# A change to a kernel

A Trainium2 kernel in Tile for eight cores. Each change is traced through the code before it is run; then its result is given, and at the end why.

## The inputs

From the reference program:

~~~python
kernel_name = 'mk_sandwich_d1_jaxref_r4_623ace'
~~~

The reference program's inputs, by name, type and shape, before any split over the cores:

~~~text
L0_attn_x: bfloat16 [2, 2048, 256]
L0_attn_ln1_g: bfloat16 [256]
L0_attn_ln1_b: bfloat16 [256]
L0_attn_ln2_g: bfloat16 [256]
L0_attn_ln2_b: bfloat16 [256]
L0_attn_time_decay: bfloat16 [256]
L0_attn_time_first: bfloat16 [256]
L0_attn_time_mix_k: bfloat16 [256]
L0_attn_time_mix_v: bfloat16 [256]
L0_attn_time_mix_r: bfloat16 [256]
L0_attn_att_Wk: bfloat16 [256, 256]
L0_attn_att_Wv: bfloat16 [256, 256]
L0_attn_att_Wr: bfloat16 [256, 256]
L0_attn_att_Wo: bfloat16 [256, 256]
L0_attn_cm_k: bfloat16 [256]
L0_attn_cm_r: bfloat16 [256]
L0_attn_ffn_Wk: bfloat16 [1024, 256]
L0_attn_ffn_Wr: bfloat16 [256, 256]
L0_attn_ffn_Wv: bfloat16 [256, 1024]
L0_ffn_ln1_g: bfloat16 [256]
L0_ffn_ln1_b: bfloat16 [256]
L0_ffn_ln2_g: bfloat16 [256]
L0_ffn_ln2_b: bfloat16 [256]
L0_ffn_Wq: bfloat16 [256, 256]
L0_ffn_Wk: bfloat16 [256, 256]
L0_ffn_Wv: bfloat16 [256, 256]
L0_ffn_Wo: bfloat16 [256, 256]
L0_ffn_Wg: bfloat16 [256, 8]
L0_ffn_W1: bfloat16 [8, 256, 1024]
L0_ffn_b1: bfloat16 [8, 1024]
L0_ffn_W2: bfloat16 [8, 1024, 256]
L0_ffn_b2: bfloat16 [8, 256]
~~~

## The kernel

This version passes the check below. Parts that the changes do not touch are left out, as marked.

~~~python
import contextlib
import math
import ml_dtypes
import numpy as np
from concourse import bass, mybir
F = mybir.dt.float32
HB = mybir.dt.bfloat16
FH = mybir.dt.float16
AF = mybir.ActivationFunctionType
ALU = mybir.AluOpType
AX = mybir.AxisListType
PSUM = bass.MemoryType.PSUM
EPS = 1e-5
GAMMA = 3.4
L_LO, L_HI = 1e-28, 1e30
NEG = -1e38
LS, LS_LN = 2.0 ** -40, -40 * math.log(2.0)
def input_shard_spec():
    return {}
def _tables():
    tab = np.zeros((8, 26), np.float32)
    for pid in range(8):
        b, r = divmod(pid, 4)
        for R in range(8):
# ... lines 25 to 32 left out
def kernel(tc, ins, outs):
    nc = tc.nc
    out = outs[0]
    A = lambda n: ins["L0_attn_" + n]
    B = lambda n: ins["L0_ffn_" + n]
    ALL = [list(range(8))]
    V, S, G, T, SY = nc.vector, nc.scalar, nc.gpsimd, nc.tensor, nc.sync
# ... lines 40 to 49 left out
    with tc.tile_pool(name="cp", bufs=1) as cp, contextlib.ExitStack() as _stk:
        astk = contextlib.ExitStack()
        ap = astk.enter_context(tc.tile_pool(name="ap", bufs=1))
        xf = A("x")[:, :, :].rearrange("b t c -> (b t) c")
        def wload(name, src, eng, rows, pool=cp):
            t = pool.tile([128, rows // 128, src.shape[1]], HB, name=name)
            eng.dma_start(out=t[:], in_=src[:, :].rearrange("(n p) c -> p n c", p=128))
            return t
        identb = cp.tile([128, 128], HB, name="identb")
        S.dma_start(out=identb[:], in_=c_eyeb[:, :])
# ... lines 60 to 63 left out
        xo = cp.tile([128, 4, 256], HB, name="xo")
        xh = cp.tile([2, 256], HB, name="xh")
        SY.dma_start(out=xo[:], in_=xf[bass.ds(pid * 512, 512), :].rearrange("(n p) c -> p n c", p=128))
        ph = (pid * 512 + 4095) & 4095
        ph2 = (pid * 512 + 4094) & 4095
        SY.dma_start(out=xh[0:1, :], in_=xf[bass.ds(ph, 1), :])
        SY.dma_start(out=xh[1:2, :], in_=xf[bass.ds(ph2, 1), :])
        tab = cp.tile([128, 26], F, name="tab")
        perm = cp.tile([2, 2], HB, name="perm")
        SY.dma_start(out=perm[:], in_=c_perm[:, :])
        SY.dma_start(out=tab[:], in_=c_tab[bass.ds(pid, 1), :].to_broadcast([128, 26]))
        prow = cp.tile([7, 256], HB, name="prow")
        prow2 = cp.tile([8, 256], HB, name="prow2")
# ... lines 77 to 84 left out
        iota = ap.tile([128, 513], F, name="iota")
        SY.dma_start(out=iota[:], in_=c_iota[:, :].to_broadcast([128, 513]))
# ... lines 87 to 90 left out
        ind8t = cp.tile([128, 8], HB, name="ind8t")
        SY.dma_start(out=ind8t[:], in_=c_ind8[:, :])
# ... lines 93 to 95 left out
        wo = wload("wo", B("Wo"), SY, 256)
        wg = wload("wg", B("Wg"), SY, 256)
        b1r = cp.tile([64, 128], HB, name="b1r")
        SY.dma_start(out=b1r[:], in_=B("b1")[:, :].rearrange("e (n f) -> (e n) f", f=128))
        b2t = cp.tile([8, 256], HB, name="b2t")
        SY.dma_start(out=b2t[:], in_=B("b2")[:, :])
        y = cp.tile([128, 4, 256], F, name="y")
        z0 = cp.tile([128, 4, 256], F, name="z0")
        hmask, hneg = tab[:, 24:25], tab[:, 25:26]
        def bn(pool, src, n, P=128, tag=""):
            mv = pool.tile([P, n, 2], F, name="mv" + tag)
            for i in range(n):
                st = pool.tile([P, 6], F, name="st" + tag, bufs=4)
                V.bn_stats(st[:], src(i))
                V.bn_aggr(mv[:, i, :], st[:])
            return mv
        def rstd(pool, mv, n, scale, bias, P=128, tag=""):
            r = pool.tile([P, n], F, name="rs" + tag)
            S.activation(r[:], mv[:, :, 1], AF.Ln, scale=scale, bias=bcol(bias)[:P, :])
            S.activation(r[:], r[:], AF.Exp, scale=-0.5)
            return r
        bc = {}
        def bcol(v):
            if v not in bc:
                t = cp.tile([128, 1], F, name="bc%d" % len(bc))
                V.memset(t[:], v)
                bc[v] = t
            return bc[v]
# ... lines 124 to 130 left out
        onesb = cp.tile([128, 128], HB, name="onesb")
        V.memset(onesb[:], 1.0)
        Kt = cp.tile([128, 8, 512], FH, name="Kt")
        Qt = cp.tile([128, 8, 512], FH, name="Qt")
        wz = ap.tile([128, 512], HB, name="wz")
        V.memset(wz[:], 0.0)
        Va = cp.tile([128, 8, 4, 2, 32], FH, name="Va")
# ... lines 138 to 142 left out
        with astk, tc.tile_pool(name="aps", bufs=1, space=PSUM) as pp:
            def tp():
                return pp.tile([128, 2, 512], FH, name="tp", bufs=2)
            def mm():
                return pp.tile([128, 512], F, name="mm", bufs=4)
            identh = cp.tile([128, 128], FH, name="identh")
# ... lines 149 to 154 left out
            def parts(mvx, sx, n, P, tag):
                nm = ap.tile([P, n], F, name="nm" + tag)
                V.scalar_tensor_tensor(nm[:], mvx[:, :, 0], -1.0, sx[:], op0=ALU.mult, op1=ALU.mult)
                res = []
                for q, src in enumerate((sx, nm)):
                    hb = ap.tile([P, n], HB, name="hb%d%s" % (q, tag))
                    lo = ap.tile([P, n], F, name="lo%d%s" % (q, tag))
                    V.tensor_copy(hb[:], src[:])
                    V.tensor_sub(lo[:], src[:], hb[:])
                    res += [src, lo]
                return res
            pk = parts(mv, s2, 4, 128, "a")
            pkh = parts(mvh, s2h, 1, 2, "h")
            dg = ap.tile([128, 4, 4, 128], HB, name="dg")
# ... lines 169 to 171 left out
            dgh = ap.tile([2, 4, 2], HB, name="dgh")
            for q in range(4):
                V.tensor_scalar(dgh[:, q, :], perm[:], pkh[q][:, 0:1], None, op0=ALU.mult)
            ptp = pp.tile([128, 2, 16], HB, name="sm", bufs=1)
            for ct in range(2):
                T.transpose(ptp[:, ct, 0:7], prow[:, ct * 128:(ct + 1) * 128], identb[:7, :7])
            pT = cp.tile([128, 2, 16], F, name="pT")
            pT2 = cp.tile([128, 2, 8], F, name="pT2")
            V.tensor_copy(pT[:, :, 0:7], ptp[:, :, 0:7])
            par = lambda i, ct: pT[:, ct, i:i + 1] if i < 7 else pT2[:, ct, i - 7:i - 6]
            wdec = cp.tile([128, 2], F, name="wdec")
# ... lines 183 to 185 left out
            uc = cp.tile([128, 2], F, name="uc")
            V.tensor_scalar(uc[:], pT[:, :, 6], C1, None, op0=ALU.add)
            zps = [mm(), mm()]
            zph = pp.tile([128, 2, 2], F, name="sm", bufs=1)
# ... lines 190 to 197 left out
            iw = ap.tile([128, 2, 513], F, name="iw")
            for ot in range(2):
                S.activation(iw[:, ot], iota[:], AF.Copy, scale=wdec[:, ot:ot + 1])
            def wT(dst_fn, src, nrow, ncol):
                for ct in range(ncol):
                    for r0 in range(0, nrow, 4):
                        n = min(4, nrow - r0)
                        t = pp.tile([128, 512], HB, name="tw", bufs=2, tag="tp")
                        for r in range(n):
                            T.transpose(t[:, r * 128:(r + 1) * 128], src[:, r0 + r, ct * 128:(ct + 1) * 128], identb[:])
                        dst_fn(ct, r0 * 128, n * 128, t)
            wT3 = ap.tile([128, 3, 2, 256], HB, name="wT3")
            for j, wr_ in enumerate((wk_r, wv_r, wr_r)):
                wT(lambda ct, o, n, t, j=j: S.copy(wT3[:, j, ct, :], t[:, :256]), wr_, 2, 2)
            xaT = ap.tile([128, 2, 514], F, name="xaT")
# ... lines 213 to 217 left out
            df = ap.tile([128, 2, 513], F, name="df")
            x32 = ap.tile([128, 2, 2, 513], F, name="x32")
            xhi = ap.tile([128, 3, 2, 513], FH, name="xhi")
            xlo = ap.tile([128, 2, 2, 513], FH, name="xlo")
# ... lines 222 to 228 left out
            kS = ap.tile([128, 2, 513], F, name="kS")
            vS = ap.tile([128, 2, 513], F, name="vS")
            er = ap.tile([128, 2, 513], F, name="er")
            psh = pp.tile([128, 6], F, name="sm", bufs=1)
# ... lines 233 to 256 left out
            wps = pp.tile([128, 512], F, name="wps", bufs=1)
            for _ in range(30):
                T.matmul(wps[:], lhsT=wz[:, 0:128], rhs=wz[:], start=True, stop=True)
            st = ap.tile([128, 3, 2, 513], F, name="st")
# ... lines 261 to 267 left out
            e1 = ap.tile([128, 2, 511], F, name="e1")
            e2 = ap.tile([128, 2, 511], F, name="e2")
            e2v = ap.tile([128, 2, 511], F, name="e2v")
# ... lines 271 to 281 left out
            sm = ap.tile([128, 3, 2], F, name="smr")
            V.tensor_copy(sm[:], st[:, :, :, 512])
            sall = ap.tile([128, 8, 3, 2], F, name="sall")
            with tc.collective(replica_groups=ALL, shared_outs=[sall[:]], sems=1) as cc:
                cc.remote_dma_broadcast_einops(sall[:].rearrange("p r s o -> p r (s o)"), sm[:].rearrange("p s o -> p (s o)"),
                                               remote_sem=cc.sems[0], repeat="R p f -> S p R f")
                cc.wait_inc(cc.sems[0], 16, acquire=[sall[:]])
            m1 = ap.tile([128, 2, 513], F, name="m1")
            E2 = ap.tile([128, 2, 513], F, name="E2")
# ... lines 291 to 302 left out
            cw = ap.tile([128, 2, 8], F, name="cw")
            for ot in range(2):
                V.scalar_tensor_tensor(cw[:, ot, :], tab[:, 0:8], wdec[:, ot:ot + 1], tab[:, 16:24], op0=ALU.mult, op1=ALU.add)
            pall = ap.tile([128, 2, 8], F, name="pall")
            V.tensor_add(pall[:], cw[:], sall[:, :, 2, :].rearrange("p r o -> p o r"))
            pm = ap.tile([128, 2], F, name="pm")
# ... lines 309 to 315 left out
            ab = ap.tile([128, 2, 2], F, name="ab")
            V.tensor_mul(pall[:], pall[:], tab[:, 8:16].unsqueeze(1).to_broadcast([128, 2, 8]))
            for s_ in range(2):
                abx = ap.tile([128, 2, 8], F, name="abx", bufs=2)
                V.tensor_mul(abx[:], pall[:], sall[:, :, s_, :].rearrange("p r o -> p o r"))
                V.reduce_sum(ab[:, s_, :], abx[:], axis=AX.X)
            rw = ap.tile([128, 2, 513], FH, name="rw")
# ... lines 323 to 329 left out
            ptp2 = pp.tile([128, 2, 8], HB, name="sm", bufs=1)
# ... lines 331 to 334 left out
            b1p = pp.tile([128, 64], HB, name="tw", bufs=2, tag="tp")
            T.transpose(b1p[:], b1r[:], identb[:64, :64])
            b1T = cp.tile([128, 64], F, name="b1T")
            V.tensor_copy(b1T[:], b1p[:])
            woT = ap.tile([128, 2, 256], HB, name="woT")
            wT(lambda ct, o, n, t: S.copy(woT[:, ct, o:o + n], t[:, :n]), wo_r, 2, 2)
            fkT = ap.tile([128, 2, 1024], HB, name="fkT")
            wT(lambda ct, o, n, t: S.mul(fkT[:, ct, o:o + n], t[:, :n], 0.0625), fk_r, 8, 2)
            frT = ap.tile([128, 2, 256], HB, name="frT")
            wT(lambda ct, o, n, t: S.copy(frT[:, ct, o:o + n], t[:, :n]), fr_r, 2, 2)
            fvT = ap.tile([128, 8, 256], HB, name="fvT")
            c256 = ap.tile([128, 1], F, name="c256")
# ... lines 347 to 349 left out
            x0h = ap.tile([2, 256], F, name="x0h")
            nm1 = ap.tile([128, 4], F, name="nm1")
            nm1h = ap.tile([2, 1], F, name="nm1h")
# ... lines 353 to 356 left out
            x0b = ap.tile([128, 2, 4, 256], FH, name="x0b")
# ... lines 358 to 361 left out
            x1h = ap.tile([1, 256], F, name="x1h")
# ... lines 363 to 378 left out
            nm2 = ap.tile([128, 4], F, name="nm2")
            V.scalar_tensor_tensor(nm2[:], mv2[:, :, 0], -1.0, t2[:], op0=ALU.mult, op1=ALU.mult)
            z2 = ap.tile([128, 4, 256], FH, name="zz")
            z2h = ap.tile([1, 256], FH, name="z2h")
# ... lines 383 to 390 left out
            xcT = ap.tile([128, 2, 513], FH, name="xcT")
            zt = tp()
            zth = pp.tile([128, 2, 2], FH, name="sm", bufs=1)
# ... lines 394 to 404 left out
            df2 = ap.tile([128, 2, 512], FH, name="df2")
            xk2 = ap.tile([128, 2, 512], FH, name="xk2")
            xr2 = ap.tile([128, 2, 512], FH, name="xr2")
# ... lines 408 to 414 left out
            kk = ap.tile([128, 8, 512], FH, name="kk")
            for h in range(8):
# ... lines 417 to 419 left out
                rl = ap.tile([128, 512], F, name="rl", bufs=3)
# ... lines 421 to 425 left out
            sg = ap.tile([128, 4, 256], F, name="sg")
# ... lines 427 to 441 left out
            def rsm(mvx, i, scale, bias, tag):
                r = ap.tile([128, 2, 2], F, name="rm" + tag, bufs=2)
                S.activation(r[:, 0], mvx[:, i:i + 2, 1], AF.Ln, scale=scale, bias=bcol(bias)[:, :])
                S.activation(r[:, 0], r[:, 0], AF.Exp, scale=-0.5)
                V.scalar_tensor_tensor(r[:, 1], mvx[:, i:i + 2, 0], -1.0, r[:, 0], op0=ALU.mult, op1=ALU.mult)
                return r
            z4 = ap.tile([128, 4, 256], FH, name="zz")
            mv3 = ap.tile([128, 4, 2], F, name="mv3")
            mv4 = ap.tile([128, 4, 2], F, name="mv4")
            for i in range(0, 4, 2):
                for k in (i, i + 1):
                    bst = ap.tile([128, 6], F, name="bst", bufs=4)
# ... lines 454 to 456 left out
                for k in (i, i + 1):
                    S.activation(x2[:, k, :], x2[:, k, :], AF.Identity, scale=r[:, 0, k - i:k - i + 1], bias=r[:, 1, k - i:k - i + 1])
                    V.tensor_add(y[:, k, :], x2[:, k, :], xo[:, k, :])
                    bst = ap.tile([128, 6], F, name="bst", bufs=4)
# ... lines 461 to 468 left out
            wkg = ap.tile([128, 2, 256], FH, name="wkg")
# ... lines 470 to 475 left out
            zT = ap.tile([128, 2, 512], FH, name="zT")
            hT = ap.tile([128, 2, 512], FH, name="hT")
# ... lines 478 to 480 left out
            ks = ap.tile([128, 2, 512], FH, name="ks")
            qs = ap.tile([128, 2, 512], FH, name="qs")
            sqk = ap.tile([128, 2, 512], HB, name="sqk")
            sqq = ap.tile([128, 2, 512], HB, name="sqq")
            vs = ap.tile([128, 8, 4, 32], FH, name="vs")
            sak = ap.tile([128, 2], F, name="sak")
            sakb = ap.tile([128, 2], HB, name="sakb")
# ... lines 488 to 499 left out
            for i in range(4):
# ... lines 501 to 503 left out
                src = ps[:, :256].rearrange("p (h s d) -> p s h d", h=2, s=8)
                V.tensor_copy(vs[:, :, i, :].rearrange("p s (h d) -> p s h d", h=2), src)
            nk = ap.tile([8, 2], F, name="nk")
            cs = ap.tile([8, 2, 512], F, name="cs")
            csh = ap.tile([8, 2, 512], FH, name="csh")
            V.tensor_copy(sakb[:], sak[:])
            psn = pp.tile([128, 2], F, name="sm", bufs=1)
            T.matmul(psn[0:8, :], lhsT=ind8t[:], rhs=sakb[:], start=True, stop=True)
            V.tensor_scalar(nk[:], psn[0:8, :], GAMMA * GAMMA / (512.0 * 16.0), None, op0=ALU.mult)
            for hl in range(2):
                ps = mm()
                T.matmul(ps[0:8, :], lhsT=ind8t[:], rhs=sqq[:, hl, :], start=True, stop=True)
                S.activation(cs[:, hl, :], ps[0:8, :], AF.Ln, scale=nk[:, hl:hl + 1], bias=bcol(1e-12)[0:8, :])
                S.activation(csh[:, hl, :], cs[:, hl, :], AF.Exp, scale=0.5)
            Vr = cp.tile([128, 8, 4, 32], FH, name="Vr")
            with tc.collective(replica_groups=ALL, shared_outs=[Kt[:], Qt[:], Vr[:]], sems=3) as cc:
                def send(dst, row, n, src, sem):
                    for hl in range(2):
                        for base in (0, 64):
                            o = base + 32 * hl + row
                            cc.remote_dma_broadcast_einops(dst[o:o + n], src[:, hl, :], remote_sem=cc.sems[sem],
                                                           rearrange="R (S d) t -> S d R t", sizes=dict(d=n))
                send(Kt, 0, 16, ks, 0)
                send(Qt, 0, 16, qs, 1)
                send(Qt, 16, 1, csh, 1)
                cc.remote_dma_broadcast_einops(Vr[:], vs[:], remote_sem=cc.sems[2], rearrange="R p S i c -> S p R i c")
                cc.wait_inc(cc.sems[0], 64, acquire=[Kt[:]])
                cc.wait_inc(cc.sems[1], 128, acquire=[Qt[:]])
                cc.wait_inc(cc.sems[2], 16, acquire=[Vr[:]])
        wp = _stk.enter_context(tc.tile_pool(name="wp", bufs=1))
        w1 = wp.tile([128, 8, 2, 1024], HB, name="w1")
        w2 = wp.tile([128, 8, 8, 256], HB, name="w2")
        for e in range(8):
            G.dma_start(out=w1[:, e], in_=B("W1")[e, :, :].rearrange("(n p) f -> p n f", p=128))
            G.dma_start(out=w2[:, e], in_=B("W2")[e, :, :].rearrange("(n p) d -> p n d", p=128))
        V.tensor_copy(Va[:, :, :, :, 0:16], Vr[:].rearrange("p r i (h d) -> p r i h d", h=2))
        onesh = wp.tile([128, 1], FH, name="onesh")
        V.memset(onesh[:], 1.0)
        of = out[:, :, :].rearrange("b t c -> (b t) c")
        def attend(bp, good):
            pools = []
            def ms(dt=F):
                return pools[-1].tile([128, 512], dt, name="ms" if dt == F else "mh", bufs=2 if len(pools) == 1 else 8, tag="ms")
            def warm():
                if len(pools) == 1:
                    T.matmul(ms()[:], lhsT=w1[:, 0, 0, 0:128], rhs=w1[:, 0, 0, 0:512], start=True, stop=True)
            def post(rd, acc):
                last = rd == 3
                ac = bp.tile([64, 8, 128], F, name="ac", bufs=2)
                for b in range(2):
                    V.tensor_copy(ac[:, 4 * b:4 * b + 4, :], acc[64 * b:64 * b + 64, :].rearrange("p (r t) -> p r t", r=4))
                cl = bp.tile([128, 2, 2, 128], F, name="cl", bufs=2)
                with tc.collective(replica_groups=ALL, shared_outs=[cl[:]], sems=1) as cc:
                    for s_ in range(2):
                        for hl in range(2):
                            o = 32 * hl + 16 * s_
                            cc.remote_dma_broadcast_einops(cl[:, s_, hl, :], ac[o:o + 16], remote_sem=cc.sems[0],
                                                           rearrange="R d S t -> S (R d) t")
                    cc.wait_inc(cc.sems[0], 64, acquire=[cl[:]])
                yield 2
                rc = bp.tile([128, 2, 128], F, name="rc", bufs=2)
                V.tensor_scalar(rc[:], cl[:, 1], L_LO, None, op0=ALU.max)
                V.reciprocal(rc[:], rc[:])
                cn = bp.tile([128, 2, 128], FH, name="cn", bufs=2)
                V.tensor_mul(cn[:], cl[:, 0], rc[:])
                yield 3
                xb = bp.tile([128, 256], F, name="xb", bufs=2)
                ps = ms()
                for hl in range(2):
                    T.matmul(ps[:, :256], lhsT=cn[:, hl, :], rhs=wo[:, hl, :], start=hl == 0, stop=hl == 1)
                V.tensor_add(xb[:], ps[:, :256], z0[:, rd, :])
                mv = bn(bp, lambda i: xb[:], 1, tag="e")
                warm()
                yield 1
                t6 = rstd(bp, mv, 1, 1.0, EPS, tag="e")
                z5 = bp.tile([128, 256], FH, name="z5", bufs=2)
                V.tensor_scalar(z5[:], xb[:], mv[:, 0, 0:1], t6[:], op0=ALU.subtract, op1=ALU.mult)
                warm()
                yield 1
                warm()
                yield 1
                zt = ms(FH)
                xt = bp.tile([128, 2, 128], FH, name="xt", bufs=2)
                for ct in range(2):
                    T.transpose(zt[:, ct * 128:(ct + 1) * 128], z5[:, ct * 128:(ct + 1) * 128], identh[:])
                for ct in range(2):
                    V.tensor_scalar(xt[:, ct, :], zt[:, ct * 128:(ct + 1) * 128], par(13, ct), par(14, ct), op0=ALU.mult, op1=ALU.add)
                warm()
                yield 1
                lg = ms()
                for ct in range(2):
                    T.matmul(lg[:, 0:8], lhsT=xt[:, ct, :], rhs=wg[:, ct, :], start=ct == 0, stop=ct == 1)
                lgs = bp.tile([128, 8], F, name="lgs", bufs=2)
                srt = bp.tile([128, 8], F, name="srt", bufs=2)
                wt = bp.tile([128, 8], F, name="wt", bufs=2)
                ws = bp.tile([128, 1], F, name="ws", bufs=2)
                V.tensor_copy(lgs[:], lg[:, 0:8])
                V.max(srt[:], lgs[:])
                V.tensor_scalar(wt[:], lgs[:], srt[:, 0:1], None, op0=ALU.subtract)
                hp = bp.tile([128, 64, 128], FH, name="hp", bufs=2)
                h1 = bp.tile([128, 64, 128], FH, name="h1", bufs=1)
                for f4 in range(16):
                    ps = ms()[:].rearrange("p (k t) -> p k t", k=4)
                    for k in range(4):
                        e, f = divmod(4 * f4 + k, 8)
                        for ct in range(2):
                            T.matmul(ps[:, k, :], lhsT=w1[:, e, ct, f * 128:(f + 1) * 128], rhs=xt[:, ct, :], start=ct == 0, stop=ct == 1)
                    V.tensor_add(hp[:, 4 * f4:4 * f4 + 4, :], ps, b1T[:, 4 * f4:4 * f4 + 4].unsqueeze(2).to_broadcast([128, 4, 128]))
                    if f4 == 1:
                        S.activation(wt[:], wt[:], AF.Exp)
                        V.scalar_tensor_tensor(wt[:], lgs[:], srt[:, 1:2], wt[:], op0=ALU.is_ge, op1=ALU.mult, accum_out=ws[:])
                        V.reciprocal(ws[:], ws[:])
                        V.tensor_scalar(wt[:], wt[:], ws[:], None, op0=ALU.mult)
                        wth = bp.tile([128, 8], FH, name="wth", bufs=2)
                        V.tensor_copy(wth[:], wt[:])
                        if good is not None:
                            gd = bp.tile([128, 2, 128], F, name="gd", bufs=2)
                            V.tensor_scalar(gd[:], cl[:, 1], L_LO, None, op0=ALU.is_ge)
                            V.scalar_tensor_tensor(gd[:], cl[:, 1], L_HI, gd[:], op0=ALU.is_le, op1=ALU.mult, accum_out=good[:, rd:rd + 1])
                    if f4 == 5:
                        wtT = ms(FH)
                        T.transpose(wtT[0:8, 0:128], wth[:], identh[:])
                        wts = bp.tile([8, 128], FH, name="wts", bufs=2)
                        V.tensor_copy(wts[:], wtT[0:8, 0:128])
                    if f4 == 8:
                        yp = ms()
                        T.matmul(yp[:, :256], lhsT=wts[:], rhs=b2t[:], start=True, stop=True)
                        V.tensor_add(xb[:], yp[:, :256], xb[:])
                    if f4 == 9 and last and good is not None:
                        with tc.collective(replica_groups=ALL, shared_outs=[goods[:]], sems=1) as cc:
                            cc.remote_dma_broadcast_einops(goods[:].rearrange("p r s -> p r s"), good[:], remote_sem=cc.sems[0], repeat="R p f -> S p R f")
                            cc.wait_inc(cc.sems[0], 16, acquire=[goods[:]])
                        gh = bp.tile([128, 32], FH, name="gh")
                        V.tensor_copy(gh[:], goods[:].rearrange("p r s -> p (r s)"))
                    yield 1
                if last and good is not None:
                    gp = ms()
                    T.matmul(gp[0:1, 0:32], lhsT=onesh[:], rhs=gh[:], start=True, stop=True)
                    gs = bp.tile([1, 1], F, name="gs")
                    V.reduce_sum(gs[:], gp[0:1, 0:32], axis=AX.X)
                    V.tensor_scalar(flag[:], gs[:], 8 * 128 * 1024.0, None, op0=ALU.not_equal)
                order = [0, 1, 2, 3, 4, 5, 6, 7] if last else [6, 7, 0, 1, 2, 3, 4, 5]
                step = 1 if last else 2
                for o in range(0, 8, step):
                    o = 8 * order[o]
                    S.activation(h1[:, o:o + 8 * step, :], hp[:, o:o + 8 * step, :], AF.Gelu_apprx_tanh)
                tc.keep_in_program_order(S.preload_act_table_set("natural_log_exp_and_others"))
                yield 1
                for e in order:
                    yp = ms()
                    for f in range(8):
                        T.matmul(yp[:, :256], lhsT=h1[:, 8 * e + f, :], rhs=w2[:, e, f, :], start=f == 0, stop=f == 7)
                    V.scalar_tensor_tensor(xb[:], yp[:, :256], wt[:, e:e + 1], xb[:], op0=ALU.mult, op1=ALU.add)
                mv = bn(bp, lambda i: xb[:], 1, tag="f")
                yield 4
                t7 = rstd(bp, mv, 1, 1.0, EPS, tag="f")
                ob = bp.tile([128, 256], HB, name="ob", bufs=2)
                V.tensor_scalar(xb[:], xb[:], mv[:, 0, 0:1], t7[:], op0=ALU.subtract, op1=ALU.mult)
                V.tensor_add(ob[:], xb[:], y[:, rd, :])
                oall = bp.tile([128, 8, 256], HB, name="oall", bufs=2)
                with tc.collective(replica_groups=ALL, shared_outs=[oall[:]], sems=1) as cc:
                    cc.remote_dma_broadcast_einops(oall[:], ob[:], remote_sem=cc.sems[0], repeat="R p f -> S p R f")
                    cc.wait_inc(cc.sems[0], 16, acquire=[oall[:]])
                o4 = of.rearrange("(r i p) c -> i p r c", r=8, p=128)
                for h in range(2):
                    SY.dma_start(out=o4[rd, :, 4 * h:4 * h + 4, :], in_=oall[:, 4 * h:4 * h + 4, :])
            units = [(rd, kt, b, hl) for rd in range(4) for kt in range(16) for b in range(2) for hl in range(2)]
            groups, o = [], 0
            while o < 256:
                groups.append(units[o:o + (2 if len(groups) % 2 else 3)])
                o += len(groups[-1])
            accs, pend, bg = {}, [], []
            def av(upto):
                while len(pend) >= 4 and pend[3][0] < upto:
                    for _, (rd, kt, b, hl), p in [pend.pop(0) for _ in range(4)]:
                        if (kt, b, hl) == (0, 0, 0):
                            accs[rd] = pp.tile([128, 512], F, name="acc", bufs=1)
                        j = 32 * (2 * b + hl)
                        T.matmul(accs[rd][j:j + 32, :], lhsT=Va[:, 4 * b + kt // 4, kt % 4, hl, :], rhs=p,
                                 start=kt == 0, stop=kt == 15)
                    if kt == 15:
                        t_ = post(rd, accs[rd])
                        bg.append([next(t_), t_])
            with tc.tile_pool(name="tps", bufs=1, space=PSUM) as pp, tc.manual_schedule(engines={mybir.EngineType.PE, mybir.EngineType.Activation}):
                pools.append(pp)
                for n, g in enumerate(groups):
                    nb = 2 if n % 2 else 3
                    sp = pp.tile([128, nb, 512], F, name="spB" if n % 2 else "spA", bufs=1)
                    for i, (rd, kt, b, hl) in enumerate(g):
                        j = 32 * (2 * b + hl)
                        T.matmul(sp[:, i, :], lhsT=Kt[j:j + 32, 4 * b + kt // 4, (kt % 4) * 128:(kt % 4 + 1) * 128],
                                 rhs=Qt[j:j + 32, 4 * b:4 * b + 4, rd * 128:(rd + 1) * 128], start=True, stop=True)
                    for t_ in list(bg):
                        t_[0] -= 1
                        if t_[0] <= 0:
                            t_[0] = next(t_[1], None)
                            if t_[0] is None:
                                bg.remove(t_)
                    pt = bp.tile([128, 3, 512], HB, name="pt", bufs=5)
                    S.activation(pt[:, :len(g), :], sp[:, :len(g), :], AF.Exp)
                    pend.extend((n, u, pt[:, i, :]) for i, u in enumerate(g))
                    av(n - 1)
                av(len(groups))
            with tc.tile_pool(name="eps", bufs=1, space=PSUM) as pp:
                pools.append(pp)
                for t_ in bg:
                    for _ in t_[1]:
                        pass
        good = wp.tile([128, 4], F, name="good")
        goods = wp.tile([128, 8, 4], F, name="goods")
        flag = wp.tile([1, 1], mybir.dt.int32, name="flag")
        with tc.tile_pool(name="tp", bufs=1) as bp:
            attend(bp, good)
        bad = nc.values_load(flag[0:1, 0:1], min_val=0, max_val=1)
        with tc.If(bad != 0):
            with tc.tile_pool(name="fb", bufs=1) as fb, tc.tile_pool(name="fbs", bufs=1, space=PSUM) as fp:
                mx = fb.tile([128, 4, 16], F, name="mx")
                for c in range(4):
                    b, j = c // 2, 32 * c
                    for qt in range(16):
                        sc = fp.tile([128, 4, 512], F, name="sc", bufs=1)
                        for kr in range(4):
                            T.matmul(sc[:, kr, :], lhsT=Qt[j:j + 16, 4 * b + qt // 4, (qt % 4) * 128:(qt % 4 + 1) * 128],
                                     rhs=Kt[j:j + 16, 4 * b + kr, :], start=True, stop=True)
                        V.reduce_max(mx[:, c, qt:qt + 1], sc[:].rearrange("p a b -> p (a b)"), axis=AX.X)
                mh = fb.tile([128, 64], FH, name="mh")
                V.tensor_copy(mh[:], mx[:].rearrange("p c q -> p (c q)"))
                mp = fp.tile([64, 128], FH, name="mp", bufs=1)
                T.transpose(mp[:], mh[:], identh[:])
                mt = fb.tile([64, 128], FH, name="mt")
                V.tensor_copy(mt[:], mp[:])
                for c in range(4):
                    SY.dma_start(out=Qt[32 * c + 16:32 * c + 17, 4 * (c // 2):4 * (c // 2) + 4, :], in_=mt[16 * c:16 * c + 16, :])
            with tc.tile_pool(name="tp2", bufs=1) as bp:
                attend(bp, None)
~~~

## The check

Each version is built for the chip and then run in the instruction-level simulator with its race detector on. The run must end, and the outputs must be finite and agree with the reference within bounds. A version can fail by a data race, a semaphore race, a deadlock, NaN or inf, wrong values, a read of memory that it has not written, or a refusal by the build. The simulator fills memory that was never written with NaN and refuses most reads of bytes that still belong to an earlier tile. Tile gives a tile its slot at its first write; tiles of one tag take their slots in the order in which the code first writes them, while other ready work may be reordered; a deadlock over slots is found when the kernel is built. The race detector takes semaphore waits and drains, with what follows from them, as order. Queue order serves between TensorE's matmuls and transposes, except in the row-tile case below; on another engine it does not order a compute instruction's write after an earlier compute instruction's read, whatever the distance. It also counts as data races, when nothing orders them, two engines on one PSUM bank and 32-partition quadrant, reads included; two matmuls from different row tiles of one tiling mode into one bank and quadrant; and two Pool instructions in which different Q7 cores both read or both write the same 16 partitions, the cores being counted from each operand's start partition. A wait on an engine's compute instruction covers its earlier compute instructions. Most reads of SBUF or PSUM bytes last written under another tensor's name are refused, padding included.

## Change 1, to the kernel above

~~~diff
--- before.py
+++ after.py
@@ -547,126 +547,201 @@
             def warm():
                 if len(pools) == 1:
                     T.matmul(ms()[:], lhsT=w1[:, 0, 0, 0:128], rhs=w1[:, 0, 0, 0:512], start=True, stop=True)
-            def post(rd, acc):
-                last = rd == 3
-                ac = bp.tile([64, 8, 128], F, name="ac", bufs=2)
-                for b in range(2):
-                    V.tensor_copy(ac[:, 4 * b:4 * b + 4, :], acc[64 * b:64 * b + 64, :].rearrange("p (r t) -> p r t", r=4))
-                cl = bp.tile([128, 2, 2, 128], F, name="cl", bufs=2)
-                with tc.collective(replica_groups=ALL, shared_outs=[cl[:]], sems=1) as cc:
-                    for s_ in range(2):
-                        for hl in range(2):
-                            o = 32 * hl + 16 * s_
-                            cc.remote_dma_broadcast_einops(cl[:, s_, hl, :], ac[o:o + 16], remote_sem=cc.sems[0],
-                                                           rearrange="R d S t -> S (R d) t")
-                    cc.wait_inc(cc.sems[0], 64, acquire=[cl[:]])
-                yield 2
-                rc = bp.tile([128, 2, 128], F, name="rc", bufs=2)
-                V.tensor_scalar(rc[:], cl[:, 1], L_LO, None, op0=ALU.max)
-                V.reciprocal(rc[:], rc[:])
-                cn = bp.tile([128, 2, 128], FH, name="cn", bufs=2)
-                V.tensor_mul(cn[:], cl[:, 0], rc[:])
-                yield 3
-                xb = bp.tile([128, 256], F, name="xb", bufs=2)
-                ps = ms()
-                for hl in range(2):
-                    T.matmul(ps[:, :256], lhsT=cn[:, hl, :], rhs=wo[:, hl, :], start=hl == 0, stop=hl == 1)
-                V.tensor_add(xb[:], ps[:, :256], z0[:, rd, :])
-                mv = bn(bp, lambda i: xb[:], 1, tag="e")
-                warm()
-                yield 1
-                t6 = rstd(bp, mv, 1, 1.0, EPS, tag="e")
-                z5 = bp.tile([128, 256], FH, name="z5", bufs=2)
-                V.tensor_scalar(z5[:], xb[:], mv[:, 0, 0:1], t6[:], op0=ALU.subtract, op1=ALU.mult)
-                warm()
-                yield 1
-                warm()
-                yield 1
-                zt = ms(FH)
-                xt = bp.tile([128, 2, 128], FH, name="xt", bufs=2)
-                for ct in range(2):
-                    T.transpose(zt[:, ct * 128:(ct + 1) * 128], z5[:, ct * 128:(ct + 1) * 128], identh[:])
-                for ct in range(2):
-                    V.tensor_scalar(xt[:, ct, :], zt[:, ct * 128:(ct + 1) * 128], par(13, ct), par(14, ct), op0=ALU.mult, op1=ALU.add)
-                warm()
-                yield 1
-                lg = ms()
-                for ct in range(2):
-                    T.matmul(lg[:, 0:8], lhsT=xt[:, ct, :], rhs=wg[:, ct, :], start=ct == 0, stop=ct == 1)
-                lgs = bp.tile([128, 8], F, name="lgs", bufs=2)
-                srt = bp.tile([128, 8], F, name="srt", bufs=2)
-                wt = bp.tile([128, 8], F, name="wt", bufs=2)
-                ws = bp.tile([128, 1], F, name="ws", bufs=2)
-                V.tensor_copy(lgs[:], lg[:, 0:8])
-                V.max(srt[:], lgs[:])
-                V.tensor_scalar(wt[:], lgs[:], srt[:, 0:1], None, op0=ALU.subtract)
-                hp = bp.tile([128, 64, 128], FH, name="hp", bufs=2)
-                h1 = bp.tile([128, 64, 128], FH, name="h1", bufs=1)
-                for f4 in range(16):
+            def rsq(mv, tag):
+                v = bp.tile([128, 3], F, name="rv" + tag, bufs=2)
+                iy = bp.tile([128, 1], mybir.dt.int32, name="ri" + tag, bufs=2)
+                V.tensor_scalar(v[:, 0:1], mv[:, 0, 1:2], EPS, None, op0=ALU.add)
+                V.tensor_scalar(iy[:], v[:, 0:1].bitcast(mybir.dt.int32), 1, None, op0=ALU.logical_shift_right)
+                V.tensor_scalar(iy[:], iy[:], -1.0, float(0x5F3759DF), op0=ALU.mult, op1=ALU.add)
+                V.tensor_scalar(v[:, 1:2], v[:, 0:1], -0.5, None, op0=ALU.mult)
+                r = bp.tile([128, 1], F, name="rr" + tag, bufs=2)
+                src = iy[:].bitcast(F)
+                for _ in range(3):
+                    V.scalar_tensor_tensor(v[:, 2:3], src, v[:, 1:2], src, op0=ALU.mult, op1=ALU.mult)
+                    V.scalar_tensor_tensor(r[:], v[:, 2:3], 1.5, src, op0=ALU.add, op1=ALU.mult)
+                    src = r[:]
+                return r
+            class Q:
+                def __init__(q, rd, acc):
+                    q.rd, q.last = rd, rd == 3
+                    ac = bp.tile([64, 8, 128], F, name="ac", bufs=2)
+                    for b in range(2):
+                        src = acc[64 * b:64 * b + 64, :].rearrange("p (r t) -> p r t", r=4)
+                        if q.last and b:
+                            S.copy(ac[:, 4 * b:4 * b + 4, :], src)
+                        else:
+                            V.tensor_copy(ac[:, 4 * b:4 * b + 4, :], src)
+                    q.cl = cl = bp.tile([128, 2, 2, 128], F, name="cl", bufs=2)
+                    with tc.collective(replica_groups=ALL, shared_outs=[cl[:]], sems=1) as cc:
+                        for s_ in range(2):
+                            for hl in range(2):
+                                o = 32 * hl + 16 * s_
+                                cc.remote_dma_broadcast_einops(cl[:, s_, hl, :], ac[o:o + 16], remote_sem=cc.sems[0],
+                                                               rearrange="R d S t -> S (R d) t")
+                        cc.wait_inc(cc.sems[0], 64, acquire=[cl[:]])
+                def norm(q):
+                    rc = bp.tile([128, 2, 128], F, name="rc", bufs=2)
+                    V.tensor_scalar(rc[:], q.cl[:, 1], L_LO, None, op0=ALU.max)
+                    V.reciprocal(rc[:], rc[:])
+                    q.cn = bp.tile([128, 2, 128], FH, name="cn", bufs=2)
+                    V.tensor_mul(q.cn[:], q.cl[:, 0], rc[:])
+                def proj(q):
+                    q.xb = bp.tile([128, 256], F, name="xb", bufs=2)
+                    ps = ms()
+                    for hl in range(2):
+                        T.matmul(ps[:, :256], lhsT=q.cn[:, hl, :], rhs=wo[:, hl, :], start=hl == 0, stop=hl == 1)
+                    V.tensor_add(q.xb[:], ps[:, :256], z0[:, q.rd, :])
+                    mv = bn(bp, lambda i: q.xb[:], 1, tag="e")
+                    t6 = rsq(mv, "e")
+                    q.z5 = bp.tile([128, 256], FH, name="z5", bufs=2)
+                    V.tensor_scalar(q.z5[:], q.xb[:], mv[:, 0, 0:1], t6[:], op0=ALU.subtract, op1=ALU.mult)
+                def tr(q):
+                    zt = ms(FH)
+                    q.xt = bp.tile([128, 2, 128], FH, name="xt", bufs=2)
+                    for ct in range(2):
+                        T.transpose(zt[:, ct * 128:(ct + 1) * 128], q.z5[:, ct * 128:(ct + 1) * 128], identh[:])
+                    for ct in range(2):
+                        V.tensor_scalar(q.xt[:, ct, :], zt[:, ct * 128:(ct + 1) * 128], par(13, ct), par(14, ct), op0=ALU.mult, op1=ALU.add)
+                    q.hp = bp.tile([128, 64, 128], FH, name="hp", bufs=2)
+                    q.h1 = q.hp
+                def route(q):
+                    lg = ms()
+                    for ct in range(2):
+                        T.matmul(lg[:, 0:8], lhsT=q.xt[:, ct, :], rhs=wg[:, ct, :], start=ct == 0, stop=ct == 1)
+                    q.lgs = bp.tile([128, 8], F, name="lgs", bufs=2)
+                    q.srt = bp.tile([128, 8], F, name="srt", bufs=2)
+                    q.wt = bp.tile([128, 8], F, name="wt", bufs=2)
+                    hs = bp.tile([128, 1], F, name="hs", bufs=2)
+                    V.tensor_copy(q.lgs[:], lg[:, 0:8])
+                    V.max(q.srt[:], q.lgs[:])
+                    V.tensor_add(hs[:], q.srt[:, 0:1], q.srt[:, 1:2])
+                    V.tensor_scalar(hs[:], hs[:], 0.5, None, op0=ALU.mult)
+                    V.tensor_scalar(q.wt[:], q.lgs[:], hs[:], None, op0=ALU.subtract)
+                def weights(q):
+                    S.activation(q.wt[:], q.wt[:], AF.Tanh)
+                    V.tensor_scalar(q.wt[:], q.wt[:], 0.5, 0.5, op0=ALU.mult, op1=ALU.add)
+                    V.scalar_tensor_tensor(q.wt[:], q.lgs[:], q.srt[:, 1:2], q.wt[:], op0=ALU.is_ge, op1=ALU.mult)
+                    q.wth = bp.tile([128, 8], FH, name="wth", bufs=2)
+                    V.tensor_copy(q.wth[:], q.wt[:])
+                    if good is not None:
+                        gd = bp.tile([128, 2, 128], F, name="gd", bufs=2)
+                        V.tensor_scalar(gd[:], q.cl[:, 1], L_LO, None, op0=ALU.is_ge)
+                        V.scalar_tensor_tensor(gd[:], q.cl[:, 1], L_HI, gd[:], op0=ALU.is_le, op1=ALU.mult, accum_out=good[:, q.rd:q.rd + 1])
+                def up(q, f4, direct=False):
                     ps = ms()[:].rearrange("p (k t) -> p k t", k=4)
                     for k in range(4):
                         e, f = divmod(4 * f4 + k, 8)
                         for ct in range(2):
-                            T.matmul(ps[:, k, :], lhsT=w1[:, e, ct, f * 128:(f + 1) * 128], rhs=xt[:, ct, :], start=ct == 0, stop=ct == 1)
-                    V.tensor_add(hp[:, 4 * f4:4 * f4 + 4, :], ps, b1T[:, 4 * f4:4 * f4 + 4].unsqueeze(2).to_broadcast([128, 4, 128]))
+                            T.matmul(ps[:, k, :], lhsT=w1[:, e, ct, f * 128:(f + 1) * 128], rhs=q.xt[:, ct, :], start=ct == 0, stop=ct == 1)
+                    if direct:
+                        for k in range(4):
+                            c = 4 * f4 + k
+                            S.activation(q.h1[:, c, :], ps[:, k, :], AF.Gelu_apprx_tanh, bias=b1T[:, c:c + 1])
+                    else:
+                        V.tensor_add(q.hp[:, 4 * f4:4 * f4 + 4, :], ps, b1T[:, 4 * f4:4 * f4 + 4].unsqueeze(2).to_broadcast([128, 4, 128]))
                     if f4 == 1:
-                        S.activation(wt[:], wt[:], AF.Exp)
-                        V.scalar_tensor_tensor(wt[:], lgs[:], srt[:, 1:2], wt[:], op0=ALU.is_ge, op1=ALU.mult, accum_out=ws[:])
-                        V.reciprocal(ws[:], ws[:])
-                        V.tensor_scalar(wt[:], wt[:], ws[:], None, op0=ALU.mult)
-                        wth = bp.tile([128, 8], FH, name="wth", bufs=2)
-                        V.tensor_copy(wth[:], wt[:])
-                        if good is not None:
-                            gd = bp.tile([128, 2, 128], F, name="gd", bufs=2)
-                            V.tensor_scalar(gd[:], cl[:, 1], L_LO, None, op0=ALU.is_ge)
-                            V.scalar_tensor_tensor(gd[:], cl[:, 1], L_HI, gd[:], op0=ALU.is_le, op1=ALU.mult, accum_out=good[:, rd:rd + 1])
+                        q.weights()
                     if f4 == 5:
                         wtT = ms(FH)
-                        T.transpose(wtT[0:8, 0:128], wth[:], identh[:])
-                        wts = bp.tile([8, 128], FH, name="wts", bufs=2)
-                        V.tensor_copy(wts[:], wtT[0:8, 0:128])
+                        T.transpose(wtT[0:8, 0:128], q.wth[:], identh[:])
+                        q.wts = bp.tile([8, 128], FH, name="wts", bufs=2)
+                        V.tensor_copy(q.wts[:], wtT[0:8, 0:128])
                     if f4 == 8:
                         yp = ms()
-                        T.matmul(yp[:, :256], lhsT=wts[:], rhs=b2t[:], start=True, stop=True)
-                        V.tensor_add(xb[:], yp[:, :256], xb[:])
-                    if f4 == 9 and last and good is not None:
-                        with tc.collective(replica_groups=ALL, shared_outs=[goods[:]], sems=1) as cc:
-                            cc.remote_dma_broadcast_einops(goods[:].rearrange("p r s -> p r s"), good[:], remote_sem=cc.sems[0], repeat="R p f -> S p R f")
-                            cc.wait_inc(cc.sems[0], 16, acquire=[goods[:]])
-                        gh = bp.tile([128, 32], FH, name="gh")
-                        V.tensor_copy(gh[:], goods[:].rearrange("p r s -> p (r s)"))
+                        T.matmul(yp[:, :256], lhsT=q.wts[:], rhs=b2t[:], start=True, stop=True)
+                        V.tensor_add(q.xb[:], yp[:, :256], q.xb[:])
+                def gelu(q, o, n):
+                    S.activation(q.h1[:, o:o + n, :], q.hp[:, o:o + n, :], AF.Gelu_apprx_tanh)
+                def down(q, e):
+                    yp = ms()
+                    for f in range(8):
+                        T.matmul(yp[:, :256], lhsT=q.h1[:, 8 * e + f, :], rhs=w2[:, e, f, :], start=f == 0, stop=f == 7)
+                    V.scalar_tensor_tensor(q.xb[:], yp[:, :256], q.wt[:, e:e + 1], q.xb[:], op0=ALU.mult, op1=ALU.add)
+                def fin(q):
+                    mv = bn(bp, lambda i: q.xb[:], 1, tag="f")
+                    t7 = rsq(mv, "f")
+                    ob = bp.tile([128, 256], HB, name="ob", bufs=2)
+                    V.tensor_scalar(q.xb[:], q.xb[:], mv[:, 0, 0:1], t7[:], op0=ALU.subtract, op1=ALU.mult)
+                    V.tensor_add(ob[:], q.xb[:], y[:, q.rd, :])
+                    oall = bp.tile([128, 8, 256], HB, name="oall", bufs=2)
+                    with tc.collective(replica_groups=ALL, shared_outs=[oall[:]], sems=1) as cc:
+                        cc.remote_dma_broadcast_einops(oall[:], ob[:], remote_sem=cc.sems[0], repeat="R p f -> S p R f")
+                        cc.wait_inc(cc.sems[0], 16, acquire=[oall[:]])
+                    o4 = of.rearrange("(r i p) c -> i p r c", r=8, p=128)
+                    for h in range(2):
+                        SY.dma_start(out=o4[q.rd, :, 4 * h:4 * h + 4, :], in_=oall[:, 4 * h:4 * h + 4, :])
+            qs_ = {}
+            def post(rd, acc):
+                q = qs_[rd] = Q(rd, acc)
+                if q.last:
+                    return
+                yield 2
+                q.norm()
+                yield 3
+                q.proj()
+                for _ in range(3):
+                    warm()
                     yield 1
-                if last and good is not None:
-                    gp = ms()
-                    T.matmul(gp[0:1, 0:32], lhsT=onesh[:], rhs=gh[:], start=True, stop=True)
-                    gs = bp.tile([1, 1], F, name="gs")
-                    V.reduce_sum(gs[:], gp[0:1, 0:32], axis=AX.X)
-                    V.tensor_scalar(flag[:], gs[:], 8 * 128 * 1024.0, None, op0=ALU.not_equal)
-                order = [0, 1, 2, 3, 4, 5, 6, 7] if last else [6, 7, 0, 1, 2, 3, 4, 5]
-                step = 1 if last else 2
-                for o in range(0, 8, step):
-                    o = 8 * order[o]
-                    S.activation(h1[:, o:o + 8 * step, :], hp[:, o:o + 8 * step, :], AF.Gelu_apprx_tanh)
-                tc.keep_in_program_order(S.preload_act_table_set("natural_log_exp_and_others"))
+                q.tr()
+                warm()
+                yield 1
+                q.route()
+                for f4 in range(16):
+                    q.up(f4)
+                    yield 1
+                if rd == 2:
+                    return
+                order = [6, 7, 0, 1, 2, 3, 4, 5]
+                for o in order[::2]:
+                    q.gelu(8 * o, 16)
+                tc.keep_in_program_order(S.preload_act_table_set("exp_and_others"))
                 yield 1
                 for e in order:
-                    yp = ms()
-                    for f in range(8):
-                        T.matmul(yp[:, :256], lhsT=h1[:, 8 * e + f, :], rhs=w2[:, e, f, :], start=f == 0, stop=f == 7)
-                    V.scalar_tensor_tensor(xb[:], yp[:, :256], wt[:, e:e + 1], xb[:], op0=ALU.mult, op1=ALU.add)
-                mv = bn(bp, lambda i: xb[:], 1, tag="f")
-                yield 4
-                t7 = rstd(bp, mv, 1, 1.0, EPS, tag="f")
-                ob = bp.tile([128, 256], HB, name="ob", bufs=2)
-                V.tensor_scalar(xb[:], xb[:], mv[:, 0, 0:1], t7[:], op0=ALU.subtract, op1=ALU.mult)
-                V.tensor_add(ob[:], xb[:], y[:, rd, :])
-                oall = bp.tile([128, 8, 256], HB, name="oall", bufs=2)
-                with tc.collective(replica_groups=ALL, shared_outs=[oall[:]], sems=1) as cc:
-                    cc.remote_dma_broadcast_einops(oall[:], ob[:], remote_sem=cc.sems[0], repeat="R p f -> S p R f")
-                    cc.wait_inc(cc.sems[0], 16, acquire=[oall[:]])
-                o4 = of.rearrange("(r i p) c -> i p r c", r=8, p=128)
-                for h in range(2):
-                    SY.dma_start(out=o4[rd, :, 4 * h:4 * h + 4, :], in_=oall[:, 4 * h:4 * h + 4, :])
+                    q.down(e)
+                q.fin()
+            def tail():
+                q, p = qs_[2], qs_[3]
+                order = [6, 7, 0, 1, 2, 3, 4, 5]
+                for o in order[::2]:
+                    q.gelu(8 * o, 16)
+                p.norm()
+                q.down(6)
+                q.down(7)
+                p.proj()
+                q.down(0)
+                q.down(1)
+                p.tr()
+                p.route()
+                dn = [(q, 2), (q, 3), (q, 4), (q, 5)] + [(p, e) for e in range(8)]
+                for f4 in range(16):
+                    direct = f4 % 3 == 2
+                    p.up(f4, direct)
+                    if not direct:
+                        p.gelu(4 * f4, 4)
+                    if f4 % 2 and f4 < 8:
+                        o_, e = dn.pop(0)
+                        o_.down(e)
+                    elif f4 % 2:
+                        if f4 == 9:
+                            q.fin()
+                            if good is not None:
+                                with tc.collective(replica_groups=ALL, shared_outs=[goods[:]], sems=1) as cc:
+                                    cc.remote_dma_broadcast_einops(goods[:].rearrange("p r s -> p r s"), good[:], remote_sem=cc.sems[0], repeat="R p f -> S p R f")
+                                    cc.wait_inc(cc.sems[0], 16, acquire=[goods[:]])
+                                gh = bp.tile([128, 32], FH, name="gh")
+                                V.tensor_copy(gh[:], goods[:].rearrange("p r s -> p (r s)"))
+                        o_, e = dn.pop(0)
+                        o_.down(e)
+                while dn:
+                    if len(dn) == 2 and good is not None:
+                        gp = ms()
+                        T.matmul(gp[0:1, 0:32], lhsT=onesh[:], rhs=gh[:], start=True, stop=True)
+                        gs = bp.tile([1, 1], F, name="gs")
+                        V.reduce_sum(gs[:], gp[0:1, 0:32], axis=AX.X)
+                        V.tensor_scalar(flag[:], gs[:], 8 * 128 * 1024.0, None, op0=ALU.not_equal)
+                    o_, e = dn.pop(0)
+                    o_.down(e)
+                p.fin()
             units = [(rd, kt, b, hl) for rd in range(4) for kt in range(16) for b in range(2) for hl in range(2)]
             groups, o = [], 0
             while o < 256:
@@ -683,9 +758,11 @@
                                  start=kt == 0, stop=kt == 15)
                     if kt == 15:
                         t_ = post(rd, accs[rd])
-                        bg.append([next(t_), t_])
-            with tc.tile_pool(name="tps", bufs=1, space=PSUM) as pp, tc.manual_schedule(engines={mybir.EngineType.PE, mybir.EngineType.Activation}):
+                        bg.append([next(t_, None), t_])
+            with tc.manual_schedule(engines={mybir.EngineType.PE, mybir.EngineType.Activation}), contextlib.ExitStack() as pstk:
+                pp = pstk.enter_context(tc.tile_pool(name="tps", bufs=1, space=PSUM))
                 pools.append(pp)
+                tc.keep_in_program_order(S.preload_act_table_set("exp_and_others"))
                 for n, g in enumerate(groups):
                     nb = 2 if n % 2 else 3
                     sp = pp.tile([128, nb, 512], F, name="spB" if n % 2 else "spA", bufs=1)
@@ -704,11 +781,12 @@
                     pend.extend((n, u, pt[:, i, :]) for i, u in enumerate(g))
                     av(n - 1)
                 av(len(groups))
-            with tc.tile_pool(name="eps", bufs=1, space=PSUM) as pp:
-                pools.append(pp)
                 for t_ in bg:
                     for _ in t_[1]:
                         pass
+                pstk.close()
+                pools.append(pstk.enter_context(tc.tile_pool(name="eps", bufs=1, space=PSUM)))
+                tail()
         good = wp.tile([128, 4], F, name="good")
         goods = wp.tile([128, 8, 4], F, name="goods")
         flag = wp.tile([1, 1], mybir.dt.int32, name="flag")
~~~

### Trace

1. Hunks in order.
 - `rsq` replaces `rstd` inside `attend`: int32 tile `ri*`, fp32 `rv*`, `rr*`, two slots each.
 - `post` is split into class `Q`. `h1` becomes an alias of `hp`; `ws` and the exp weights give way to `hs` and Tanh; for the last round half of `acc` is copied by ScalarE.
 - `up(..., direct)` may run Gelu straight from PSUM with `bias=b1T`.
 - New `post` generator: rd 3 returns at once, rd 2 returns after `up`. New `tail` interleaves rounds 2 and 3.
 - `next(t_, None)`; the manual schedule now also covers the drain and the tail; `pstk` closes `tps` and opens `eps`; the preload set becomes `exp_and_others`.

2. `rsq` arithmetic. `v0 = var + EPS`. The shift is an int32-to-int32 bit operation on a bitcast of `v[:, 0:1]`, so raw bits pass through. The next line computes `-iy + 0x5F3759DF` in fp32. Does rounding spoil it? The Trainium skill says integer operands are converted and exact only below 2^24. Here values are near 5e8 to 1.6e9, so errors are tens of units in a 2^23 mantissa, about 1e-5 relative in a seed already only good to some 3%. Each step gives `(src*(-0.5v)*src + 1.5)*src`, which is Newton's step. Three trips take 3% to about 2e-3, then 5e-6, then fp32 rounding. The seed is positive and fits int32. `v1` is written before trip 1, and `src` is `iy`, then `r`, both written earlier. Closed.

3. Routing weights. `hs = (l1+l2)/2`; `wt = tanh(l - hs)*0.5 + 0.5`. For the top expert this is sigmoid(l1-l2), equal to 1/(1+exp(l2-l1)); for the second, sigmoid(l2-l1). They sum to 1, and `is_ge srt[:, 1:2]` zeroes the others. The removed normalisation is therefore not missed. `accum_out=ws` disappears together with its readers.

4. Generator control. Can `t_[0] -= 1` meet None? Groups are 3,2,3,2,...: 256 units make 103 groups, n = 0..102. The last unit of rd 3 is in group 102. Inside the loop the last call is `av(101)`, whose test `pend[3][0] < 101` rejects group 102. So rd 3 reaches `post` only in `av(len(groups))`, after the loop; None is appended, and the drain `for _ in t_[1]` finds an exhausted generator. Rounds 0 to 2 yield 2 first. Both `qs_[2]` and `qs_[3]` exist before `tail()`.

5. Round 2 timing. Its 192nd unit lies in group 76, so `post` starts at n=78. It takes 2+3+3+1 countdowns and then sixteen `up` calls, which may run past n=102; the drain finishes the remainder with `len(pools)==1`, using the two `ms` banks. All 64 chunks of `q.hp` are issued before `tail`.

6. Slots. `hp` has two: round 2 takes round 0's, round 3 takes round 1's. Round 1 starts near n=53 and ends about 26 groups later with `down` and `fin`, well before the tail. Thus round 3's first `hp` write needs only accesses already earlier in program order, even while round 2's tile lives on. `xb`, `cl`, `wt`, `lgs`, `srt`, `xt`, `wth`, `wts` all have two slots and the same pairing. `mve` and `mvf` have one slot, but are consumed within `proj` and `fin`. No circular wait arises from holding PE and Activation to program order: no tile is accessed after the write that needs its slot. SBUF falls by `h1`, 16 KiB per partition, against additions of a few bytes.

7. PSUM. `tps`: spA 3 + spB 2 + acc 1 + ms 2 = 8 banks. `pstk.close()` precedes entry of `eps`, with `ms` at 8 banks, so both are not held together. `ms` uses `pools[-1]`, while `sp` and `acc` use `pp` before the close. Each tail `ms` tile is evacuated by its next V or S line.

8. Last `acc` evacuation. `V.tensor_copy` reads partitions 0–63 and `S.copy` 64–127 of one bank: quadrants 0–1 against 2–3. The Trainium skill states that different quadrants of a bank do not collide. The two writes fill `ac[:, 0:4]` and `ac[:, 4:8]`, disjoint, and the collective reads `ac` afterwards as a tracked access.

9. Tail order. `dn` has 12 entries. f4=1,3,5,7 pop round 2's experts 2–5; 6,7,0,1 were done before. At f4=9 `q.fin()` follows all eight. Then p's expert 0 needs chunks 0–7, and 0–39 are ready; f4=11 gives 1, 13 gives 2, and at f4=15 expert 3 needs 24–31, all present. The while loop finishes 4–7. Direct groups are f4=2,5,8,11,14: each writes its four chunks itself with the bias. The others go through `tensor_add` and `p.gelu(4*f4, 4)`. Every chunk gets one Gelu.

10. In-place Gelu. `q.h1 = q.hp` makes input and output identical tiles with identical element positions; `down` reads after it. Could a later `tensor_add` overwrite activated values? Chunks per f4 are disjoint, so no.

11. The flag. `p.weights()` runs at f4=1 and fills `good[:, 3:4]`; rounds 0–2 filled theirs earlier. The `goods` collective follows at f4=9, `gh` after it, and `gp` when two entries remain. `b2` is added to `q.xb` at f4=8 in the drain or loop, and to `p.xb` before p's first `down`.

12. Tables. Exp and Tanh share `exp_and_others`; Ln no longer occurs in `attend`. The skill says the compiler places a load before an activation that needs one. A wrong result from a stale table is not indicated.

13. Added operands: the fp32 `b1T[:, c:c+1]` bias has 128 partitions, PSUM input to ScalarE is legal, and GpSimd is given no PSUM operand. `_tables` is partly left out, and no altered line depends on it.

14. Weighing: no certain fault remains. The riskiest new access is round 2's `hp` staying live across the pool change while round 3 fills the other slot; `name="hp", bufs=2`, with round 1 finished, closes it. Lesser doubts are the builder's treatment of the integer shift operand and of a pool change inside the manual schedule. The forecast is a pass.

Verdict before the run: it passes the check (chance of passing: 77 in 100).

### Result

The version passed the check.

## Why change 1 passed

A near version deadlocked:

~~~text
concourse.bass_interp.DeadlockException: Deadlock detected!
Tile h1_2942 (needed by I-2965, InstActivation from kernel.py::654) is waiting for a slot of tag 'h1' (without tag= or offset=, a tile's tag is its name) of pool 'tp' (bufs=1); all of that tag's slots are held by h1_2521.
If the tiles on a line above must be live at the same time, raise bufs= for their tag or give some of them another tag.
Core 0, ins I-2976, InstActivation from kernel.py::621 deadlocked waiting for instruction I-2965, InstActivation from kernel.py::654 to start in instruction I-2976
[cut]
~~~

From that version to this one:

~~~diff
--- before.py
+++ after.py
@@ -604,5 +604,5 @@
                         V.tensor_scalar(q.xt[:, ct, :], zt[:, ct * 128:(ct + 1) * 128], par(13, ct), par(14, ct), op0=ALU.mult, op1=ALU.add)
                     q.hp = bp.tile([128, 64, 128], FH, name="hp", bufs=2)
-                    q.h1 = bp.tile([128, 64, 128], FH, name="h1", bufs=1)
+                    q.h1 = q.hp
                 def route(q):
                     lg = ms()
~~~

The easiest place to break is the activated buffer in `tail`, where rounds 2 and 3 are live together. Round 3's first `p.gelu(4*f4, 4)`, at f4=0, comes before `q.down` of experts 2 to 5, which read round 2's `h1` at f4=1, 3, 5 and 7.

The near version gave `h1` one slot. Its message shows a Gelu activation of `gelu` needing a new `h1` while `h1_2521` (likely round 2's) holds the slot, and the Tanh of `weights` waiting behind that Gelu. `manual_schedule` keeps Activation and PE in program order. Likely the loop closes through `T.transpose(wtT[0:8, 0:128], q.wth[:], identh[:])` at f4=5: it needs that Tanh, and stands on PE ahead of the `q.down` calls for experts 4 and 5 that would free the slot.

`q.h1 = q.hp` removes the tag. `hp` has `bufs=2`: round 2 holds one slot and round 3 takes round 1's, whose `down` and `fin` were written out before `tail`. In-place Gelu is sound because each chunk is written by `tensor_add` once, activated once at the same positions, and read only afterwards by `down`; direct chunks are written only by their activation.

The rule, that a full tag makes the first write wait, comes from the message.

The trace in hindsight. The forecast was right. Step 6 decided it, with step 10 for the in-place Gelu: round 3's `hp` takes round 1's slot, whose accesses all come earlier. The trace saw that `h1` became an alias but did not say that a one-slot `h1` would deadlock.

Step 5 is false in "may run past n=102; the drain finishes the remainder". With `post` at n=78 and 2+3+3+1 = 9 countdowns, `up` 0 falls at n=87 and `up` 15 at n=102, so all sixteen are issued in the loop and the drain only reaches `return`.

The pass settles the two doubts of step 14, the integer shift operand and the pool change inside the manual schedule, for the build and the simulator. A chip run is not run.

To carry over. When a change interleaves two rounds under a manual schedule, check for each tag whether the later round's first write comes before the earlier round's last read, and that `bufs` covers both live tiles.
